# A change to a kernel

A Trainium2 kernel in Tile for eight cores. Each change is traced through the code before it is run; then its result is given, and at the end why.

## The inputs

From the reference program:

~~~python
kernel_name = 'mk_pixart_resid_d1_seqx_r8_b65e8d'
~~~

The reference program's inputs, by name, type and shape, before any split over the cores:

~~~text
x: bfloat16 [4, 512, 128]
ctx_1024: bfloat16 [4, 77, 128]
condB_tau: bfloat16 [4]
fside_BxS2_0: bfloat16 [4, 77]
L0_xcond_Wq: bfloat16 [128, 128]
L0_xcond_bq: bfloat16 [128]
L0_xcond_Wk: bfloat16 [128, 128]
L0_xcond_bk: bfloat16 [128]
L0_xcond_Wv: bfloat16 [128, 128]
L0_xcond_bv: bfloat16 [128]
L0_xcond_Wo: bfloat16 [128, 128]
L0_xcond_bo: bfloat16 [128]
L0_ffn_expert_sel: bfloat16 [64, 128]
L0_ffn_keys: bfloat16 [64, 128, 128]
L0_ffn_values: bfloat16 [64, 128, 128]
~~~

## The kernel

This version passes the check below. Lines that stand in the diff are not repeated here, as marked.

~~~python
import math
import concourse.tile as tile
from concourse import mybir, bass
from concourse.masks import make_identity
from concourse.libnrt import PhysicalAddress, get_dma_mask_from_physical, logical_to_physical_core_id
BF = mybir.dt.bfloat16
F32 = mybir.dt.float32
ACT = mybir.ActivationFunctionType
OP = mybir.AluOpType
AX = mybir.AxisListType
BATCH = ("core_a", "core_b")
KC = 8
NQ = 16
def input_shard_spec():
    return {
        "x": (BATCH, "hbm", None),
        "ctx_1024": (BATCH, None, None),
# ... lines 18 to 261 stand in the diff
                rank = arm.logical % 8
                base = arm.logical - rank
                pd = logical_to_physical_core_id(base, arm.node_id_4, trn_type="TRN2")
                pa = PhysicalAddress.from_phys(pd)
                msk = get_dma_mask_from_physical(arm.pa.phys, pd)
                cc.remote_dma(gath[:, rank], osb[:], remote_sem=recv, pid=pa.pnc, routing_id=pa.rid, dma_engine_mask=msk)
                if rank == 0:
                    tot = 0
                    for r in range(8):
                        pr = logical_to_physical_core_id(base + r, arm.node_id_4, trn_type="TRN2")
                        tot += get_dma_mask_from_physical(pr, pd).bit_count()
                    cc.wait_inc(recv, tot, acquire=[gath[:]])
        ov = out[:].flatten().rearrange("(r p j d) -> p r j d", r=8, p=128, j=2)
        nc.sync.dma_start(out=ov[:, 0:4], in_=gath[:, 0:4])
        nc.scalar.dma_start(out=ov[:, 4:8], in_=gath[:, 4:8])
~~~

## The check

Each version is built for the chip and then run in the instruction-level simulator with its race detector on. The run must end, and the outputs must be finite and agree with the reference within bounds. A version can fail by a data race, a semaphore race, a deadlock, NaN or inf, wrong values, a read of memory that it has not written, or a refusal by the build. The simulator fills memory that was never written with NaN and refuses most reads of bytes that still belong to an earlier tile. Tile gives a tile its slot at its first write; tiles of one tag take their slots in the order in which the code first writes them, while other ready work may be reordered; a deadlock over slots is found when the kernel is built.

## Change 1, to the kernel above

~~~diff
--- before.py
+++ after.py
@@ -18,244 +18,373 @@
         "condB_tau": (BATCH,),
         "fside_BxS2_0": (BATCH, None),
     }
+class Sched:
+    LAT = {"PE": 0.22, "ACT": 0.22, "DVE": 0.14, "POOL": 0.15, "SP": 2.1}
+    def __init__(self):
+        self.ops = []
+    def add(self, eng, dur, fn, deps=(), prio=0.0, lat=None, after=0.0, take=None, free=None):
+        op = dict(eng=eng if isinstance(eng, dict) else {eng: dur}, fn=fn, deps=[d for d in deps if d is not None],
+                  prio=prio, lat=lat, after=after, take=take, free=free, end=None, idx=len(self.ops))
+        self.ops.append(op)
+        return op
+    def run(self, slots):
+        free_at = {}
+        todo = list(self.ops)
+        slot_free = {k: [0.0] * n for k, n in slots.items()}
+        order = []
+        while todo:
+            best = None
+            for op in todo:
+                if any(d["end"] is None for d in op["deps"]):
+                    continue
+                ready = max([op["after"]] + [d["end"] for d in op["deps"]])
+                if op["take"]:
+                    if not slot_free[op["take"]]:
+                        continue
+                    ready = max(ready, min(slot_free[op["take"]]))
+                for e, dur in op["eng"].items():
+                    start = max(ready, free_at.get(e, 0.0))
+                    key = (start, op["prio"], dur, op["idx"])
+                    if best is None or key < best[0]:
+                        best = (key, op, e, dur, start)
+            assert best is not None, "schedule is stuck"
+            _, op, e, dur, start = best
+            free_at[e] = start + dur
+            op["end"] = start + dur + (self.LAT[e] if op["lat"] is None else op["lat"])
+            if op["take"]:
+                s = slot_free[op["take"]]
+                s.remove(min(s))
+            if op["free"]:
+                slot_free[op["free"]].append(op["end"])
+            op["on"] = e
+            op["start"] = start
+            order.append(op)
+            todo.remove(op)
+        order.sort(key=lambda o: o["start"])
+        for op in order:
+            op["fn"](op["on"])
+        return order
 def kernel(tc, ins, outs):
     nc = tc.nc
     out = outs[0]
     SC = 1.0 / math.sqrt(8.0)
+    S = Sched()
+    NSM, NH = 3, 4
     with tc.sbuf_pool(name="sb", bufs=1) as sb, tc.psum_pool(name="pacc", bufs=1) as pacc, \
-            tc.psum_pool(name="ph", bufs=4) as ph, tc.psum_pool(name="psm", bufs=2) as psm:
+            tc.psum_pool(name="ph", bufs=NH) as ph, tc.psum_pool(name="psm", bufs=NSM) as psm:
+        T = {}
         def hbank(name):
-            return ph.tile([128, 512], F32, name=name, tag="h")
+            T[name] = ph.tile([128, 512], F32, name=name, tag="h")
+            return T[name]
         def sbank(name, dt=F32):
-            return psm.tile([128, 512 if dt == F32 else 1024], dt, name=name, tag="s")
+            T[name] = psm.tile([128, 512 if dt == F32 else 1024], dt, name=name, tag="s")
+            return T[name]
+        def row(ap):
+            return ap.rearrange("(a b) -> a b", a=1)
         xs = sb.tile([128, 2, 128], BF, name="xs")
         ctx = sb.tile([77, 128], BF, name="ctx")
         wraw = {n: sb.tile([128, 128], BF, name="w" + n) for n in "qkvo"}
         sel = sb.tile([64, 128], BF, name="sel")
-        b64 = sb.tile([4, 64], BF, name="b64")
-        b128 = sb.tile([2, 128], BF, name="b128")
+        br = {n: sb.tile([1, 256 if n == "o" else 128], BF, name="b" + n) for n in "qkvo"}
         tau = sb.tile([1, 1], BF, name="tau")
         KA = sb.tile([73, 16, 77], BF, name="KA")
-        dl = sb.tile([65, 77], BF, name="dl")
-        nc.sync.dma_start(out=xs[:], in_=ins["x"][0].rearrange("(p j) d -> p j d", j=2))
-        nc.scalar.dma_start(out=ctx[:], in_=ins["ctx_1024"][0])
-        nc.sync.dma_start(out=wraw["k"][:], in_=ins["L0_xcond_Wk"][:])
-        nc.scalar.dma_start(out=wraw["q"][:], in_=ins["L0_xcond_Wq"][:])
-        nc.sync.dma_start(out=b64[0:2, :], in_=ins["L0_xcond_bq"][:].rearrange("(a b) -> a b", a=2))
-        nc.scalar.dma_start(out=b64[2:4, :], in_=ins["L0_xcond_bk"][:].rearrange("(a b) -> a b", a=2))
-        nc.sync.dma_start(out=dl[64:65, :], in_=ins["fside_BxS2_0"][:])
-        nc.scalar.dma_start(out=tau[:], in_=ins["condB_tau"][:].rearrange("(a b) -> a b", a=1))
-        nc.sync.dma_start(out=wraw["v"][:], in_=ins["L0_xcond_Wv"][:])
-        nc.sync.dma_start(out=wraw["o"][:], in_=ins["L0_xcond_Wo"][:])
-        nc.sync.dma_start(out=b128[0:1, :], in_=ins["L0_xcond_bo"][:].rearrange("(a b) -> a b", a=1))
-        nc.sync.dma_start(out=b128[1:2, :], in_=ins["L0_xcond_bv"][:].rearrange("(a b) -> a b", a=1))
-        nc.sync.dma_start(out=sel[:], in_=ins["L0_ffn_expert_sel"][:])
-        kch, vch = [], []
-        for c in range(64 // KC):
-            t = sb.tile([128, KC, 128], BF, name=f"kc{c}")
-            nc.sync.dma_start(out=t[:], in_=ins["L0_ffn_keys"][c * KC:(c + 1) * KC].rearrange("k d e -> d k e"))
-            kch.append(t)
-        for c in range(64 // KC):
-            t = sb.tile([128, KC, 128], BF, name=f"vc{c}")
-            nc.sync.dma_start(out=t[:], in_=ins["L0_ffn_values"][c * KC:(c + 1) * KC].rearrange("k d e -> d k e"))
-            vch.append(t)
-        nc.scalar.preload_act_table_set("natural_log_exp_and_others")
+        kch = [sb.tile([128, KC, 128], BF, name=f"kc{c}") for c in range(64 // KC)]
+        vch = [sb.tile([128, KC, 128], BF, name=f"vc{c}") for c in range(64 // KC)]
         ident = sb.tile([128, 128], BF, name="ident")
-        make_identity(nc, ident[:])
         eps = sb.tile([128, 1], F32, name="eps")
-        nc.gpsimd.memset(eps[:], 1e-5)
         ones = sb.tile([128, 128], BF, name="ones")
-        nc.gpsimd.memset(ones[:], 1.0)
+        mask8 = sb.tile([64, 8], BF, name="mask8")
+        hot8 = sb.tile([73, 16], BF, name="hot8")
         mask = sb.tile([64, 8, 77], BF, name="mask")
-        nc.gpsimd.memset(mask[:], 1.0)
-        nc.gpsimd.affine_select(out=mask[:], in_=mask[:], pattern=[[-8, 8], [0, 77]], compare_op=OP.is_ge,
-                                fill=0.0, base=0, channel_multiplier=1)
-        nc.gpsimd.affine_select(out=mask[:], in_=mask[:], pattern=[[8, 8], [0, 77]], compare_op=OP.is_ge,
-                                fill=0.0, base=7, channel_multiplier=-1)
-        nc.gpsimd.memset(KA[64:73, :, :], 0.0)
-        for g in range(2):
-            nc.gpsimd.affine_select(out=KA[64:73, g * 8:(g + 1) * 8, :], in_=KA[64:73, g * 8:(g + 1) * 8, :],
-                                    pattern=[[-1, 8], [0, 77]], compare_op=OP.not_equal, fill=1.0, base=-1,
-                                    channel_multiplier=1)
-        nc.gpsimd.tensor_copy(KA[64:65, :, :], dl[64:65, :].unsqueeze(1).to_broadcast([1, 16, 77]))
         VA = sb.tile([77, 16, 9], BF, name="VA")
-        nc.gpsimd.memset(VA[:, :, 8:9], 1.0)
         QA = [sb.tile([73, 2, 128], BF, name=f"QA{j}") for j in range(2)]
         NM = [sb.tile([128, 2, 73], BF, name=f"NM{j}") for j in range(2)]
-        for j in range(2):
-            nc.gpsimd.memset(QA[j][64:65, :, :], 1.0)
-            nc.gpsimd.memset(NM[j][:], 0.0)
-            nc.gpsimd.memset(NM[j][:, :, 64:65], 1.0)
         gath = sb.tile([128, 8, 2, 128], BF, name="gath")
-        nc.gpsimd.memset(gath[:], 0.0)
         mv = sb.tile([128, 2, 2], F32, name="mv")
         rstd = sb.tile([128, 2], F32, name="rstd")
         xc = [sb.tile([128, 128], BF, name=f"xc{j}") for j in range(2)]
         xn = [sb.tile([128, 128], BF, name=f"xn{j}") for j in range(2)]
         st = sb.tile([128, 2, 6], F32, name="st")
-        for j in range(2):
-            nc.vector.bn_stats(st[:, j, :], xs[:, j, :])
-            nc.vector.bn_aggr(mv[:, j, :], st[:, j, :])
-        nc.scalar.activation(rstd[:], mv[:, :, 1], ACT.Ln, bias=eps[:])
-        nc.scalar.activation(rstd[:], rstd[:], ACT.Exp, scale=-0.5)
-        for j in range(2):
-            nc.vector.tensor_scalar(xn[j][:], xs[:, j, :], mv[:, j, 0:1], rstd[:, j:j + 1], OP.subtract, OP.mult)
-            nc.vector.tensor_scalar(xc[j][:], xs[:, j, :], mv[:, j, 0:1], None, OP.subtract)
-        ctxT = sb.tile([128, 77], BF, name="ctxT")
-        wT = {n: sb.tile([128, 128], BF, name="wT" + n) for n in "qkvo"}
+        cw = sb.tile([128, 208], BF, name="cw")
+        wT = {n: sb.tile([128, 128], BF, name="wT" + n) for n in "qvo"}
         woC = sb.tile([128, 128], BF, name="woC")
         selT = sb.tile([128, 2, 64], BF, name="selT")
         xnT = [sb.tile([128, 128], BF, name=f"xnT{j}") for j in range(2)]
-        p = sbank("tA", BF)
-        nc.tensor.transpose(p[:, 0:77], ctx[:], ident[0:77, 0:77])
-        nc.tensor.transpose(p[:, 128:256], wraw["k"][:], ident[:])
-        nc.tensor.transpose(p[:, 256:384], wraw["q"][:], ident[:])
-        nc.vector.tensor_copy(ctxT[:], p[:, 0:77])
-        nc.scalar.copy(wT["k"][:], p[:, 128:256])
-        nc.scalar.copy(wT["q"][:], p[:, 256:384])
-        p = sbank("tB", BF)
-        for j in range(2):
-            nc.tensor.transpose(p[:, j * 128:(j + 1) * 128], xn[j][:], ident[:])
-            nc.scalar.copy(xnT[j][:], p[:, j * 128:(j + 1) * 128])
-        bc = sb.tile([2, 128], BF, name="bc")
-        bm = sb.tile([2, 1], F32, name="bm")
-        bqk = sb.tile([64, 4], F32, name="bqk")
-        bvo = sb.tile([128, 3], F32, name="bvo")
-        p = sbank("tC", BF)
-        nc.tensor.transpose(p[0:64, 0:4], b64[:], ident[0:4, 0:4])
-        nc.vector.tensor_copy(bqk[:], p[0:64, 0:4])
-        p = sbank("tau_p")
-        nc.tensor.matmul(p[:, 0:1], ones[0:1, :], tau[:], start=True, stop=True)
-        nc.vector.tensor_copy(bvo[:, 2:3], p[:, 0:1])
-        for g in range(2):
-            p = sbank(f"kp{g}")
-            nc.tensor.matmul(p[0:64, 0:77], wT["k"][:, g * 64:(g + 1) * 64], ctxT[:], start=True, stop=True)
-            nc.vector.scalar_tensor_tensor(KA[0:64, g * 8:(g + 1) * 8, :],
-                                           p[0:64, 0:77].unsqueeze(1).to_broadcast([64, 8, 77]),
-                                           bqk[:, 2 + g:3 + g], mask[:], OP.add, OP.mult)
-        for j in range(2):
-            p = sbank(f"qp{j}")
-            for g in range(2):
-                nc.tensor.matmul(p[0:64, g * 128:(g + 1) * 128], wT["q"][:, g * 64:(g + 1) * 64], xnT[j][:],
-                                 start=True, stop=True)
-                nc.vector.tensor_scalar(QA[j][0:64, g, :], p[0:64, g * 128:(g + 1) * 128], bqk[:, g:g + 1],
-                                        bvo[0:64, 2:3], OP.add, OP.mult)
-        p = sbank("tD", BF)
-        nc.tensor.transpose(p[:, 0:128], wraw["v"][:], ident[:])
-        nc.tensor.transpose(p[:, 128:256], wraw["o"][:], ident[:])
-        nc.tensor.transpose(p[:, 256:320], sel[:], ident[0:64, 0:64])
-        nc.scalar.copy(wT["v"][:], p[:, 0:128])
-        nc.scalar.copy(wT["o"][:], p[:, 128:256])
-        nc.scalar.copy(selT[:, 0, :], p[:, 256:320])
-        nc.scalar.mul(selT[:, 1, :], p[:, 256:320], -1.0)
+        cols = sb.tile([128, 2], F32, name="cols")
+        kb = sb.tile([64, 2, 77], BF, name="kb")
         wm = sb.tile([128, 1], F32, name="wm")
-        p = sbank("vp")
-        nc.tensor.matmul(p[0:77, 0:128], ctxT[:], wT["v"][:], start=True, stop=True)
-        nc.vector.tensor_copy(VA[:, :, 0:8], p[0:77, 0:128].rearrange("s (h e) -> s h e", e=8))
-        nc.vector.tensor_reduce(wm[:], wT["o"][:], AX.X, OP.add)
-        nc.vector.tensor_scalar(wm[:], wm[:], 1.0 / 128, None, OP.mult)
-        nc.vector.tensor_scalar(woC[:], wT["o"][:], wm[:], None, OP.subtract)
-        nc.vector.tensor_reduce(bm[:], b128[:], AX.X, OP.add)
-        nc.vector.tensor_scalar(bm[:], bm[:], 1.0 / 128, None, OP.mult)
-        nc.vector.tensor_scalar(bc[:], b128[:], bm[:], None, OP.subtract)
-        p = sbank("tE", BF)
-        nc.tensor.transpose(p[:, 0:2], bc[:], ident[0:2, 0:2])
-        nc.tensor.transpose(p[:, 2:4], b128[:], ident[0:2, 0:2])
-        nc.vector.tensor_copy(bvo[:, 0:1], p[:, 0:1])
-        nc.vector.tensor_copy(bvo[:, 1:2], p[:, 3:4])
-        acc = [pacc.tile([128, 512], F32, name=f"acc{j}") for j in range(2)]
+        bm = sb.tile([1, 1], F32, name="bm")
+        boC = sb.tile([1, 128], BF, name="boC")
+        acc = pacc.tile([128, 512], F32, name="acc")
         xcT = [sb.tile([128, 128], BF, name=f"xcT{j}") for j in range(2)]
         grow = [sb.tile([1, 64 * 128], BF, name=f"grow{j}") for j in range(2)]
         G = [[sb.tile([128, 16, 128], BF, name=f"G{j}_{c}") for c in range(4)] for j in range(2)]
+        R = [[sb.tile([128, 512], BF, name=f"R{j}_{q}") for q in range(NQ)] for j in range(2)]
+        osb = sb.tile([128, 2, 128], BF, name="osb")
+        ctxT = cw[:, 0:77]
+        def ld(dst, src, prio, dur=0.38, deps=(), lat=2.0, eng="SP"):
+            e = {"SP": nc.sync, "POOL": nc.gpsimd, "ACT": nc.scalar}[eng]
+            return S.add(eng, dur, lambda on: e.dma_start(out=dst, in_=src), deps=deps, prio=prio, lat=lat)
+        l_ctx = ld(ctx[:], ins["ctx_1024"][0], 0)
+        l_wk = ld(wraw["k"][:], ins["L0_xcond_Wk"][:], 1)
+        l_x = ld(xs[:], ins["x"][0].rearrange("(p j) d -> p j d", j=2), 2)
+        l_wq = ld(wraw["q"][:], ins["L0_xcond_Wq"][:], 3)
+        l_tau = ld(tau[:], row(ins["condB_tau"][:]), 4)
+        l_bk = ld(br["k"][:], row(ins["L0_xcond_bk"][:]), 5)
+        l_bq = ld(br["q"][:], row(ins["L0_xcond_bq"][:]), 6)
+        hot = []
+        l_wv = ld(wraw["v"][:], ins["L0_xcond_Wv"][:], 8)
+        l_wo = ld(wraw["o"][:], ins["L0_xcond_Wo"][:], 9)
+        l_k, l_v = [], []
+        l_k.append(ld(kch[0][:], ins["L0_ffn_keys"][0:KC].rearrange("k d e -> d k e"), 10, lat=3.5))
+        l_sel = ld(sel[:], ins["L0_ffn_expert_sel"][:], 11)
+        l_bv = ld(br["v"][:], row(ins["L0_xcond_bv"][:]), 12)
+        l_bo = S.add("SP", 0.38, lambda on: nc.sync.dma_start(
+            out=br["o"][:].rearrange("a (r d) -> a r d", r=2),
+            in_=row(ins["L0_xcond_bo"][:]).unsqueeze(1).to_broadcast([1, 2, 128])), prio=13)
+        for c in range(1, 64 // KC):
+            l_k.append(ld(kch[c][:], ins["L0_ffn_keys"][c * KC:(c + 1) * KC].rearrange("k d e -> d k e"), 14 + c, dur=1.46, lat=2.5))
+        for c in range(64 // KC):
+            l_v.append(ld(vch[c][:], ins["L0_ffn_values"][c * KC:(c + 1) * KC].rearrange("k d e -> d k e"), 30 + c, dur=1.46, lat=2.5))
+        nc.scalar.preload_act_table_set("natural_log_exp_and_others")
+        make_identity(nc, ident[:])
+        nc.gpsimd.memset(ones[:], 1.0)
+        nc.gpsimd.memset(hot8[64:73, :], 0.0)
+        for g in range(2):
+            nc.gpsimd.affine_select(out=hot8[64:73, g * 8:(g + 1) * 8], in_=hot8[64:73, g * 8:(g + 1) * 8], pattern=[[-1, 8]],
+                                    compare_op=OP.not_equal, fill=1.0, base=-1, channel_multiplier=1)
+        nc.gpsimd.memset(mask8[:], 1.0)
+        nc.gpsimd.affine_select(out=mask8[:], in_=mask8[:], pattern=[[-8, 8]], compare_op=OP.is_ge,
+                                fill=0.0, base=0, channel_multiplier=1)
+        nc.gpsimd.affine_select(out=mask8[:], in_=mask8[:], pattern=[[8, 8]], compare_op=OP.is_ge,
+                                fill=0.0, base=7, channel_multiplier=-1)
+        nc.gpsimd.memset(eps[:], 1e-5)
         for j in range(2):
+            nc.gpsimd.memset(QA[j][64:65, :, :], 1.0)
+            nc.gpsimd.memset(NM[j][:], 0.0)
+            nc.gpsimd.memset(NM[j][:, :, 64:65], 1.0)
+        nc.gpsimd.memset(VA[:, :, 8:9], 1.0)
+        nc.gpsimd.memset(gath[:], 0.0)
+        nc.vector.tensor_copy(KA[64:73, :, :], hot8[64:73, :].unsqueeze(2).to_broadcast([9, 16, 77]))
+        nc.scalar.copy(mask[:], mask8[:].unsqueeze(2).to_broadcast([64, 8, 77]))
+        l_dl = S.add("SP", 0.38, lambda on: nc.sync.dma_start(
+            out=KA[64:65, :, :], in_=ins["fside_BxS2_0"][:].unsqueeze(1).to_broadcast([1, 16, 77])), prio=7)
+        def add(eng, dur, fn, deps=(), prio=0.0, **kw):
+            return S.add(eng, dur, lambda on: fn(), deps=deps, prio=prio, **kw)
+        V, A, P = nc.vector, nc.scalar, nc.tensor
+        def f():
+            p = sbank("tA", BF)
+            P.transpose(p[:, 0:77], ctx[:], ident[0:77, 0:77])
+            P.transpose(p[:, 80:208], wraw["k"][:], ident[:])
+        o_cw0 = add("PE", 0.2, f, [l_ctx, l_wk], 0, take="s")
+        o_cw1 = add("ACT", 0.18, lambda: A.copy(cw[:, 0:77], T["tA"][:, 0:77]), [o_cw0], 0)
+        o_cw = add("DVE", 0.2, lambda: V.tensor_copy(cw[:, 80:208], T["tA"][:, 80:208]), [o_cw0, o_cw1], 0, free="s")
+        def f():
+            p = sbank("tQ", BF)
+            P.transpose(p[:, 0:128], wraw["q"][:], ident[:])
+        o = add("PE", 0.11, f, [l_wq], 0.5, take="s")
+        o_wq = add("ACT", 0.25, lambda: A.copy(wT["q"][:], T["tQ"][:, 0:128]), [o], 0.5, free="s")
+        def f():
+            p = sbank("tk")
+            P.matmul(p[:, 256:257], ones[0:1, :], tau[:], start=True, stop=True)
+            for g in range(2):
+                P.matmul(p[0:64, g * 77:(g + 1) * 77], cw[:, 80 + g * 64:80 + (g + 1) * 64], ctxT, start=True, stop=False)
+                P.matmul(p[0:64, g * 77:(g + 1) * 77], br["k"][:, g * 64:(g + 1) * 64], ones[0:1, 0:77], start=False, stop=True)
+        o = add("PE", 0.4, f, [o_cw, l_tau, l_bk], 0, take="s")
+        o_tau = add("DVE", 0.07, lambda: V.tensor_copy(cols[:, 0:1], T["tk"][:, 256:257]), [o], 0)
+        o_kb = add("DVE", 0.23, lambda: V.tensor_scalar(kb[:].rearrange("r g s -> r (g s)"), T["tk"][0:64, 0:154], cols[0:64, 0:1], None, OP.mult),
+                   [o, o_tau], 0, free="s")
+        o_ka = []
+        for g in range(2):
+            o_ka.append(add("DVE", 0.45, lambda g=g: V.tensor_tensor(
+                KA[0:64, g * 8:(g + 1) * 8, :], kb[:, g:g + 1, :].to_broadcast([64, 8, 77]), mask[:], OP.mult), [o_kb], 0.4 + g))
+        o_st = []
+        for j in range(2):
+            o1 = add("DVE", 0.2, lambda j=j: V.bn_stats(st[:, j, :], xs[:, j, :]), [l_x], 0.1)
+            o_st.append(add("DVE", 0.08, lambda j=j: V.bn_aggr(mv[:, j, :], st[:, j, :]), [o1], 0.1))
+        o = add("ACT", 0.25, lambda: A.activation(rstd[:], mv[:, :, 1], ACT.Ln, bias=eps[:]), o_st, 0)
+        o_rs = add("ACT", 0.25, lambda: A.activation(rstd[:], rstd[:], ACT.Exp, scale=-0.5), [o], 0)
+        def f():
+            p = sbank("tV", BF)
+            P.transpose(p[:, 0:128], wraw["v"][:], ident[:])
+        o = add("PE", 0.11, f, [l_wv], 6, take="s")
+        o = add("ACT", 0.25, lambda: A.copy(wT["v"][:], T["tV"][:, 0:128]), [o], 6, free="s")
+        def f():
+            p = sbank("vp")
+            P.matmul(p[0:77, 0:128], ctxT, wT["v"][:], start=True, stop=True)
+        o = add("PE", 0.11, f, [o], 6, take="s")
+        o_va = add("ACT", 0.25, lambda: A.copy(VA[:, :, 0:8], T["vp"][0:77, 0:128].rearrange("s (h e) -> s h e", e=8)), [o], 6, free="s")
+        def f():
+            p = sbank("tO", BF)
+            P.transpose(p[:, 0:128], wraw["o"][:], ident[:])
+        o = add("PE", 0.11, f, [l_wo], 7, take="s")
+        o_wo = add("ACT", 0.25, lambda: A.copy(wT["o"][:], T["tO"][:, 0:128]), [o], 7, free="s")
+        o = add("DVE", 0.2, lambda: V.tensor_reduce(wm[:], wT["o"][:], AX.X, OP.add), [o_wo], 7)
+        o = add("DVE", 0.07, lambda: V.tensor_scalar(wm[:], wm[:], 1.0 / 128, None, OP.mult), [o], 7)
+        o_woC = add("DVE", 0.16, lambda: V.tensor_scalar(woC[:], wT["o"][:], wm[:], None, OP.subtract), [o], 7)
+        o = add("DVE", 0.2, lambda: V.tensor_reduce(bm[:], br["o"][:, 0:128], AX.X, OP.add), [l_bo], 7)
+        o = add("DVE", 0.07, lambda: V.tensor_scalar(bm[:], bm[:], 1.0 / 128, None, OP.mult), [o], 7)
+        o_boC = add("DVE", 0.16, lambda: V.tensor_scalar(boC[:], br["o"][:, 0:128], bm[:], None, OP.subtract), [o], 7)
+        def f():
+            p = sbank("tb")
+            P.matmul(p[:, 0:1], br["v"][:], ones[0:1, 0:1], start=True, stop=True)
+        o = add("PE", 0.11, f, [l_bv], 7, take="s")
+        o_bv = add("DVE", 0.07, lambda: V.tensor_copy(cols[:, 1:2], T["tb"][:, 0:1]), [o], 7, free="s")
+        def f():
+            p = sbank("tS", BF)
+            P.transpose(p[:, 0:64], sel[:], ident[0:64, 0:64])
+        o = add("PE", 0.11, f, [l_sel], 7, take="s")
+        o1 = add("DVE", 0.14, lambda: V.tensor_copy(selT[:, 0, :], T["tS"][:, 0:64]), [o], 7)
+        o_sel = add("DVE", 0.14, lambda: V.tensor_scalar(selT[:, 1, :], T["tS"][:, 0:64], -1.0, None, OP.mult), [o, o1], 7, free="s")
+        o_acc = add("PE", 0.2, lambda: P.matmul(acc[:, 0:256], ones[0:1, :], br["o"][:], start=True, stop=False, skip_group_check=True),
+                    [l_bo], 8)
+        o_xcT, o_G = [], [[], []]
+        for j in range(2):
+            pr = 1.0 + j
+            o_xn = add("DVE", 0.22, lambda j=j: V.tensor_scalar(xn[j][:], xs[:, j, :], mv[:, j, 0:1], rstd[:, j:j + 1], OP.subtract, OP.mult),
+                       [o_rs], 0.2 + j * 0.1)
+            o_xc = add("DVE", 0.16, lambda j=j: V.tensor_scalar(xc[j][:], xs[:, j, :], mv[:, j, 0:1], None, OP.subtract), [o_rs], 7)
+            def f(j=j):
+                p = sbank(f"tx{j}", BF)
+                P.transpose(p[:, 0:128], xn[j][:], ident[:])
+            o = add("PE", 0.11, f, [o_xn], pr, take="s")
+            o_xnT = add("ACT", 0.25, lambda j=j: A.copy(xnT[j][:], T[f"tx{j}"][:, 0:128]), [o], pr, free="s")
+            def f(j=j):
+                p = sbank(f"qp{j}")
+                for g in range(2):
+                    P.matmul(p[0:64, g * 128:(g + 1) * 128], wT["q"][:, g * 64:(g + 1) * 64], xnT[j][:], start=True, stop=False)
+                    P.matmul(p[0:64, g * 128:(g + 1) * 128], br["q"][:, g * 64:(g + 1) * 64], ones[0:1, :], start=False, stop=True)
+            o = add("PE", 0.44, f, [o_xnT, o_wq, l_bq], pr, take="s")
+            o_q = add("ACT", 0.35, lambda j=j: A.copy(QA[j][0:64, :, :].rearrange("r g t -> r (g t)"), T[f"qp{j}"][0:64, 0:256]), [o], pr, free="s")
+            o_red = []
             for b in range(4):
                 g = b // 2
-                s1 = hbank(f"s1_{j}{b}")
-                nc.tensor.matmul(s1[:, 0:308], QA[j][0:65, g, :], KA[0:65, b * 4:(b + 1) * 4, :].rearrange("r h s -> r (h s)"),
-                                 start=True, stop=True)
-                o = 65 + (b % 2) * 4
-                nc.vector.tensor_reduce(NM[j][:, g, o:o + 4], s1[:, 0:308].rearrange("t (h s) -> t h s", s=77),
-                                        AX.X, OP.max, negate=True)
-            p = sbank(f"nmT{j}", BF)
-            for g in range(2):
-                nc.tensor.transpose(p[0:73, g * 128:(g + 1) * 128], NM[j][:, g, :], ident[:])
-                nc.vector.tensor_copy(QA[j][64:73, g, :], p[64:73, g * 128:(g + 1) * 128])
+                def f(j=j, b=b, g=g):
+                    s1 = hbank(f"s1_{j}{b}")
+                    P.matmul(s1[:, 0:308], QA[j][0:65, g, :], KA[0:65, b * 4:(b + 1) * 4, :].rearrange("r h s -> r (h s)"),
+                             start=True, stop=True)
+                o = add("PE", 0.26, f, [o_q, o_ka[g], l_dl], pr, take="h")
+                def f(j=j, b=b, g=g):
+                    c = 65 + (b % 2) * 4
+                    V.tensor_reduce(NM[j][:, g, c:c + 4], T[f"s1_{j}{b}"][:, 0:308].rearrange("t (h s) -> t h s", s=77),
+                                    AX.X, OP.max, negate=True)
+                o_red.append(add("DVE", 0.385, f, [o], pr, free="h"))
+            def f(j=j):
+                p = sbank(f"nmT{j}", BF)
+                for g in range(2):
+                    P.transpose(p[0:73, g * 128:(g + 1) * 128], NM[j][:, g, :], ident[:])
+            o = add("PE", 0.22, f, o_red, pr, take="s")
+            o_nm = add("ACT", 0.3, lambda j=j: A.copy(QA[j][64:73, :, :].rearrange("r g t -> r (g t)"), T[f"nmT{j}"][64:73, 0:256]), [o], pr, free="s")
             PT = sb.tile([77, 16, 128], BF, name=f"PT{j}")
-            av = sbank(f"av{j}")
+            o_e = []
             for b in range(4):
-                s2 = hbank(f"s2_{j}{b}")
-                for i in range(4):
-                    h = b * 4 + i
-                    nc.tensor.matmul(s2[0:77, i * 128:(i + 1) * 128], KA[:, h, :], QA[j][:, b // 2, :], start=True, stop=True)
-                nc.scalar.activation(PT[:, b * 4:(b + 1) * 4, :].rearrange("s h t -> s (h t)"), s2[0:77, :], ACT.Exp, scale=SC)
-                for i in range(4):
-                    h = b * 4 + i
-                    nc.tensor.matmul(av[:, h * 9:(h + 1) * 9], PT[:, h, :], VA[:, h, :], start=True, stop=True)
-            avv = av[:, 0:144].rearrange("t (h e) -> t h e", e=9)
+                def f(j=j, b=b):
+                    s2 = hbank(f"s2_{j}{b}")
+                    for i in range(4):
+                        h = b * 4 + i
+                        P.matmul(s2[0:77, i * 128:(i + 1) * 128], KA[:, h, :], QA[j][:, b // 2, :], start=True, stop=True)
+                o = add("PE", 0.4, f, [o_nm], pr, take="h")
+                o_e.append(add("ACT", 0.478, lambda j=j, b=b, PT=PT: A.activation(
+                    PT[:, b * 4:(b + 1) * 4, :].rearrange("s h t -> s (h t)"), T[f"s2_{j}{b}"][0:77, :], ACT.Exp, scale=SC), [o], pr, free="h"))
+            o_av = []
+            for b in range(4):
+                def f(j=j, b=b, PT=PT):
+                    if b == 0:
+                        sbank(f"av{j}")
+                    for i in range(4):
+                        h = b * 4 + i
+                        P.matmul(T[f"av{j}"][:, h * 9:(h + 1) * 9], PT[:, h, :], VA[:, h, :], start=True, stop=True)
+                o_av.append(add("PE", 0.15, f, [o_e[b], o_va] + o_av, pr, take="s" if b == 0 else None, lat=0.05 if b < 3 else 0.22))
             rc = sb.tile([128, 16], F32, name=f"rc{j}")
             at = sb.tile([128, 16, 8], BF, name=f"at{j}")
-            nc.vector.reciprocal(rc[:], avv[:, :, 8])
-            nc.vector.tensor_tensor(at[:], avv[:, :, 0:8], rc[:].unsqueeze(2).to_broadcast([128, 16, 8]), OP.mult)
-            p = sbank(f"atT_p{j}", BF)
-            nc.tensor.transpose(p[:, 0:128], at[:].rearrange("t h e -> t (h e)"), ident[:])
+            def avv(j=j):
+                return T[f"av{j}"][:, 0:144].rearrange("t (h e) -> t h e", e=9)
+            o = add("DVE", 0.17, lambda j=j, rc=rc, avv=avv: V.reciprocal(rc[:], avv(j)[:, :, 8]), o_av, pr)
+            o = add("DVE", 0.2, lambda j=j, rc=rc, at=at, avv=avv: V.tensor_tensor(
+                at[:], avv(j)[:, :, 0:8], rc[:].unsqueeze(2).to_broadcast([128, 16, 8]), OP.mult), [o], pr, free="s")
+            def f(j=j, at=at):
+                p = sbank(f"tat{j}", BF)
+                P.transpose(p[:, 0:128], at[:].rearrange("t h e -> t (h e)"), ident[:])
+            o = add("PE", 0.11, f, [o], pr, take="s")
             aT = sb.tile([128, 128], BF, name=f"aT{j}")
-            nc.vector.tensor_scalar(aT[:], p[:, 0:128], bvo[:, 1:2], None, OP.add)
-            p = sbank(f"x2p{j}")
-            nc.tensor.matmul(p[:, 0:128], woC[:], aT[:], start=True, stop=False)
-            nc.tensor.matmul(p[:, 0:128], xc[j][:], ident[:], start=False, stop=True)
-            nc.vector.tensor_scalar(xcT[j][:], p[:, 0:128], bvo[:, 0:1], None, OP.add)
+            o_aT = add("DVE", 0.19, lambda j=j, aT=aT: V.tensor_scalar(aT[:], T[f"tat{j}"][:, 0:128], cols[:, 1:2], None, OP.add),
+                       [o, o_bv], pr, free="s")
+            def f(j=j, aT=aT):
+                p = sbank(f"x2p{j}")
+                P.matmul(p[:, 0:128], xc[j][:], ident[:], start=True, stop=False)
+                P.matmul(p[:, 0:128], boC[:], ones[0:1, :], start=False, stop=False)
+                P.matmul(p[:, 0:128], woC[:], aT[:], start=False, stop=True)
+            o_x2 = add("PE", 0.32, f, [o_aT, o_woC, o_boC, o_xc], pr, take="s")
+            o = add("DVE", 0.2, lambda j=j: V.tensor_copy(xcT[j][:], T[f"x2p{j}"][:, 0:128]), [o_x2], pr)
+            o_xcT.append(o)
             sq = sb.tile([128, 128], BF, name=f"sq{j}")
-            nc.scalar.activation(sq[:], p[:, 0:128], ACT.Square, bias=bvo[:, 0:1])
-            lp = sbank(f"lp{j}")
-            nc.tensor.matmul(lp[:, 0:128], xcT[j][:], selT[:].rearrange("d a k -> d (a k)"), start=True, stop=True)
-            nc.tensor.matmul(lp[:, 128:129], sq[:], ones[:, 0:1], start=True, stop=True)
-            nc.tensor.matmul(acc[j][:, 0:128], aT[:], wT["o"][:], start=True, stop=False)
-            nc.tensor.matmul(acc[j][:, 0:128], ident[:], xs[:, j, :], start=False, stop=False)
-            nc.tensor.matmul(acc[j][:, 0:128], ones[0:1, :], b128[0:1, :], start=False, stop=False)
+            o_sq = add("ACT", 0.25, lambda j=j, sq=sq: A.activation(sq[:], T[f"x2p{j}"][:, 0:128], ACT.Square), [o_x2, o], pr, free="s")
+            def f(j=j, sq=sq):
+                lp = sbank(f"lp{j}")
+                P.matmul(lp[:, 0:128], xcT[j][:], selT[:].rearrange("d a k -> d (a k)"), start=True, stop=True)
+                P.matmul(lp[:, 128:129], sq[:], ones[:, 0:1], start=True, stop=True)
+            o_lp = add("PE", 0.2, f, [o_sq, o_xcT[j], o_sel], pr, take="s")
+            def f(j=j, aT=aT):
+                P.matmul(acc[:, j * 128:(j + 1) * 128], aT[:], wT["o"][:], start=False, stop=False, skip_group_check=True)
+                P.matmul(acc[:, j * 128:(j + 1) * 128], ident[:], xs[:, j, :], start=False, stop=False, skip_group_check=True)
+            o_acc = add("PE", 0.22, f, [o_aT, o_wo, o_acc], 20)
             lnv = sb.tile([128, 1], F32, name=f"lnv{j}")
             r2 = sb.tile([128, 1], F32, name=f"r2{j}")
             sg = sb.tile([128, 1], F32, name=f"sg{j}")
             E = sb.tile([128, 64], F32, name=f"E{j}")
             m8 = sb.tile([128, 8], F32, name=f"m8{j}")
             gt = sb.tile([128, 64], BF, name=f"gt{j}")
-            nc.scalar.activation(lnv[:], lp[:, 128:129], ACT.Ln, bias=eps[:], scale=1.0 / 128)
-            nc.scalar.activation(r2[:], lnv[:], ACT.Exp, scale=-0.5)
-            nc.scalar.activation(sg[:], lnv[:], ACT.Exp, scale=0.5)
-            nc.scalar.activation(E[:], lp[:, 64:128], ACT.Exp, scale=r2[:])
-            nc.vector.max(m8[:], lp[:, 0:64])
-            nc.vector.tensor_scalar(E[:], E[:], 1.0, sg[:], OP.add, OP.mult)
-            nc.vector.reciprocal(E[:], E[:])
-            nc.vector.scalar_tensor_tensor(gt[:], lp[:, 0:64], m8[:, 3:4], E[:], OP.is_ge, OP.mult)
-            p = sbank(f"gT_p{j}", BF)
-            nc.tensor.transpose(p[0:64, 0:128], gt[:], ident[:])
             gT = sb.tile([64, 128], BF, name=f"gT{j}")
-            nc.vector.tensor_copy(gT[:], p[0:64, 0:128])
-            nc.scalar.dma_start(out=grow[j][:].rearrange("a (k t) -> a k t", t=128), in_=gT[:])
+            o = add("ACT", 0.24, lambda j=j, lnv=lnv: A.activation(lnv[:], T[f"lp{j}"][:, 128:129], ACT.Ln, bias=eps[:], scale=1.0 / 128), [o_lp], pr)
+            o1 = add("ACT", 0.2, lambda lnv=lnv, r2=r2: A.activation(r2[:], lnv[:], ACT.Exp, scale=-0.5), [o], pr)
+            o2 = add("ACT", 0.2, lambda lnv=lnv, sg=sg: A.activation(sg[:], lnv[:], ACT.Exp, scale=0.5), [o], pr + 0.01)
+            o3 = add("ACT", 0.25, lambda j=j, E=E, r2=r2: A.activation(E[:], T[f"lp{j}"][:, 64:128], ACT.Exp, scale=r2[:]), [o1], pr)
+            om = add("DVE", 0.13, lambda j=j, m8=m8: V.max(m8[:], T[f"lp{j}"][:, 0:64]), [o_lp], pr)
+            o = add("DVE", 0.16, lambda E=E, sg=sg: V.tensor_scalar(E[:], E[:], 1.0, sg[:], OP.add, OP.mult), [o2, o3], pr)
+            o = add("DVE", 0.47, lambda E=E: V.reciprocal(E[:], E[:]), [o], pr)
+            o = add("DVE", 0.2, lambda j=j, gt=gt, m8=m8, E=E: V.scalar_tensor_tensor(gt[:], T[f"lp{j}"][:, 0:64], m8[:, 3:4], E[:], OP.is_ge, OP.mult),
+                    [o, om], pr, free="s")
+            def f(j=j, gt=gt):
+                p = sbank(f"tg{j}", BF)
+                P.transpose(p[0:64, 0:128], gt[:], ident[:])
+            o = add("PE", 0.11, f, [o], pr, take="s")
+            o = add("DVE", 0.13, lambda j=j, gT=gT: V.tensor_copy(gT[:], T[f"tg{j}"][0:64, 0:128]), [o], pr, free="s")
+            o = S.add("POOL", 0.1, lambda on, j=j, gT=gT: nc.scalar.dma_start(out=grow[j][:].rearrange("a (k t) -> a k t", t=128), in_=gT[:]), [o], pr, lat=2.5)
             for c in range(4):
-                nc.gpsimd.partition_broadcast(G[j][c][:].rearrange("p k t -> p (k t)"),
-                                              grow[j][:, c * 2048:(c + 1) * 2048], channels=128)
-        R = [[sb.tile([128, 512], BF, name=f"R{j}_{q}") for q in range(NQ)] for j in range(2)]
-        osb = sb.tile([128, 2, 128], BF, name="osb")
+                o = add("POOL", 1.374, lambda j=j, c=c: nc.gpsimd.partition_broadcast(
+                    G[j][c][:].rearrange("p k t -> p (k t)"), grow[j][:, c * 2048:(c + 1) * 2048], channels=128), [o], pr, lat=0.15)
+                o_G[j].append(o)
         def kslice(ch, k):
             return ch[k // KC][:, k % KC, :]
+        PEQ = 0.27
+        o_last = [None, None]
+        o_fin = []
         for j in range(2):
             for q in range(NQ):
-                h = hbank(f"h{j}_{q}")
-                for i in range(4):
-                    nc.tensor.matmul(h[:, i * 128:(i + 1) * 128], kslice(kch, q * 4 + i), xcT[j][:], start=True, stop=True)
-                if q % 4 == 3:
-                    nc.vector.tensor_scalar(R[j][q][:], h[:], 0.0, None, OP.max)
-                else:
-                    nc.scalar.activation(R[j][q][:], h[:], ACT.Relu)
-        for j in range(2):
-            for q in range(NQ):
-                g = G[j][q // 4][:, (q % 4) * 4:(q % 4) * 4 + 4, :].rearrange("p k t -> p (k t)")
-                nc.vector.tensor_tensor(R[j][q][:], R[j][q][:], g, OP.mult)
-                for i in range(4):
-                    k = q * 4 + i
-                    nc.tensor.matmul(acc[j][:, 0:128], R[j][q][:, i * 128:(i + 1) * 128], kslice(vch, k),
-                                     start=False, stop=(k == 63))
-            nc.vector.tensor_copy(osb[:, j, :], acc[j][:, 0:128])
+                def f(j=j, q=q):
+                    h = hbank(f"h{j}_{q}")
+                    for i in range(4):
+                        P.matmul(h[:, i * 128:(i + 1) * 128], kslice(kch, q * 4 + i), xcT[j][:], start=True, stop=True)
+                o = add("PE", PEQ, f, [o_xcT[j], l_k[q * 4 // KC]], 30 + j * 20 + q, take="h")
+                def f(on, j=j, q=q):
+                    if on == "ACT":
+                        A.activation(R[j][q][:], T[f"h{j}_{q}"][:], ACT.Relu)
+                    else:
+                        V.tensor_scalar(R[j][q][:], T[f"h{j}_{q}"][:], 0.0, None, OP.max)
+                o = S.add({"ACT": 0.478, "DVE": 0.6}, None, f, [o], 30 + j * 20 + q, free="h")
+                def f(j=j, q=q):
+                    g = G[j][q // 4][:, (q % 4) * 4:(q % 4) * 4 + 4, :].rearrange("p k t -> p (k t)")
+                    V.tensor_tensor(R[j][q][:], R[j][q][:], g, OP.mult)
+                o = add("DVE", 0.335, f, [o, o_G[j][q // 4]], 22 + j + q / 100)
+                def f(j=j, q=q):
+                    for i in range(4):
+                        k = q * 4 + i
+                        P.matmul(acc[:, j * 128:(j + 1) * 128], R[j][q][:, i * 128:(i + 1) * 128], kslice(vch, k),
+                                 start=False, stop=(k == 63), skip_group_check=True)
+                o_last[j] = add("PE", PEQ, f, [o, l_v[q * 4 // KC], o_acc, o_last[j]], 75 + j * 20 + q)
+            o_fin.append(add("DVE", 0.2, lambda j=j: V.tensor_copy(osb[:, j, :], acc[:, j * 128:(j + 1) * 128]), [o_last[j]], 0))
+        with tc.manual_schedule():
+            order = S.run({"s": NSM, "h": NH})
         with tc.collective(replica_groups=[list(range(8))], shared_outs=[gath[:]], sems=1) as cc:
             (recv,) = cc.sems
             for arm in tc.SwitchCoreId([mybir.EngineType.Pool], n=512):
~~~

### Trace

1. The hunks in order.
   - A `Sched` class: a host-side list scheduler over engines and the slot counts "s" and "h".
   - Pools: `psm` goes to 3 slots, `ph` stays at 4, and `acc` becomes one [128,512] tile for both j.
   - Loads: biases become [1,128] rows in `br`, with `br["o"]` at [1,256]. `dl` is dropped and its DMA goes to KA row 64.
   - `hot8` and `mask8` are small patterns that are then broadcast into KA[64:73] and `mask`.
   - Weights: ctxT and wT of k share `cw`; the biases enter through K=1 matmuls; tau moves from Q to `kb`.
   - Attention, gating and FFN become `add` calls, emitted by `S.run` under `tc.manual_schedule()`.

2. PSUM banks. A [128,512] F32 or [128,1024] BF tile fills 2 KiB, which is one bank. Banks before: 2 acc + 4 h + 2 s = 8. After: 1 + 4 + 3 = 8. The Trainium skill's PSUM page gives 8 banks per partition, so the pools fit exactly.

3. Can emission place a consumer before its producer? `ready` is the maximum of the dependencies' `end`, and `end = start + dur + latency` exceeds the producer's start. `order.sort(key=lambda o: o["start"])` therefore keeps each producer first. Each pick takes the least start, and anything newly enabled starts no earlier, so picks are monotone. Tracked tile accesses then supply the semaphores for whatever order is emitted.

4. Can the slots jam? Take "s" with 3 slots. tA is taken by `o_cw0` and freed by `o_cw`, which also depends on the other reader `o_cw1`. tk is freed by `o_kb`, after `o_tau`. x2p is freed by `o_sq`, which depends on the xcT copy. lp is freed by the `gt` operation; its dependencies reach Ln, both scale Exps, the E Exp and `V.max`, so all readers precede it. av is taken once at b == 0 and freed by the `at` multiply, after the reciprocal.
   Does a holder of "s" need another "s"? Between take and free, av needs `o_e[1..3]`, which use only "h". `o_va`, `o_sel` and `o_bv` are dependencies settled before the take of the tile that uses them. No holder waits on a second "s".
   For "h", s1 is freed by its reduce, s2 by its Exp, and h{j}_{q} by the relu into a private R tile. Each needs nothing else. At q = 0, 7 and 15 the relu depends only on its own matmuls. Tile takes slots from a free pool, so the modelled count matches. `schedule is stuck` cannot arise.

5. Closures. `add` binds `fn` per call, so redefining `f` is harmless. Loop lambdas carry `j=j, b=b, PT=PT, E=E` and so on. The relu `f(on, ...)` goes straight to `S.add`, which passes the engine. In the sort key, equal `idx` occurs only for ACT 0.478 against DVE 0.6, which differ in `dur`; `key < best[0]` compares only keys, which hold numbers, so no comparison reaches a dict.

6. KA rows. `hot8[64:73]` is zeroed, then gets 1.0 where p - 1 - i = 0: row 65+i, column i, for both groups. `V.tensor_copy(KA[64:73, :, :], ...)` spreads it over 77 columns with row 64 zero. The DMA `l_dl` overwrites row 64 and is traced after that copy, an overlap that Tile orders. s1 depends on `l_dl`. Rows 0:64 come from kb times mask; mask8 keeps 8i ≤ p ≤ 8i+7, the former mask. All KA rows are written before s2 reads `KA[:, h, :]`. hot8 rows 0:64 are never read.

7. Is the score unchanged? Before it was (q+bq)·tau against (k+bk). Now `kb = (k+bk)·tau`, and Q receives bq by `br["q"]` times ones. The product is equal apart from bf16 rounding at a different place, and the fside row stays unscaled as before.

8. Accumulation in tk. The tau column is written with start=True. Group g=0 at columns 0:77 is started, then its bias row added, and only afterwards does g=1 start. The PSUM page says that a starting matmul clears the bank's bits but not its data, so finished g=0 keeps its sum. The same order in qp{j} finishes columns 0:128 before 128:256 starts. x2p uses one start followed by two additions.

9. The shared acc bank is the place for wrong sums: does a second start clear j=0's bits? The only start=True is `P.matmul(acc[:, 0:256], ones[0:1, :], br["o"][:], start=True, ...)`. It sets bits on all 256 columns over 128 partitions with bo twice, from the repeated-source DMA. Every later matmul has start=False, and all depend on `o_acc`. In the j loop `o_acc` is rebound to a chained operation, so FFN additions follow both attention additions. The chain through `o_last[j]` puts k=63 last.

10. Does reading acc[:,0:128] for osb collide with PE writing acc[:,128:256]? It is the same bank on two engines, which the PSUM page calls a collision. Here both are one tensor, and Tile's bank-level tracker serializes any same-bank pair of two engines. It costs time only. Data at 0:128 is complete through `o_last[0]`.

11. Centering. x2p = xcᵀ + boC·1 + woC·aT, with boC = bo − mean(bo). Copying it to xcT and taking an unbiased Square match the old bias adds. bv comes from `br["v"]` times a 1×1 one into cols[:,1], and is added in aT. The signs in selT, the fourth maximum and the gating formula are unchanged.

12. Operand legality. DVE and ACT read PSUM; gpsimd touches only SBUF (hot8, mask8, memsets, broadcasts). All DMAs are between SBUF and DRAM or within SBUF. `tensor_tensor` inputs all start at partition 0. The `nmT` copy reads and writes from partition 64. The odd 77-column transpose zeroes only half-word 77 of tA; the k transpose begins at 80. The add reductions write F32 wm and bm.

13. Q tail. QA[j] row 64 holds 1.0 for s1. `o_nm` rewrites 64:73 only after all four reductions, hence after all s1 reads, with row 64 again 1.0 from NM column 64. `grow` is loaded from gT by a DMA on nc.scalar, emitted after the gT copy, and read by four broadcasts that depend on it. The final switch block is unchanged and reads an osb written for both j.

14. Weighing: no certain fault was found. The riskiest new access is the two-half acc bank, closed by the single start=True over `acc[:, 0:256]` on which all later additions depend. The residue is the undisplayed behaviour of `manual_schedule` and of `skip_group_check`. The forecast is a pass.

Verdict before the run: it passes the check (chance of passing: 82 in 100).

### Result

The version passed the check.

## Why change 1 passed

A near version read memory that it had not written, or went out of bounds:

~~~text
concourse.bass_interp.WorkerFailure: Worker process crashed during simulation: 1 (exit code 1), 2 (exit code 1), 3 (exit code 1), 4 (exit code 1), 5 (exit code 1), 6 (exit code 1), 7 (exit code 1), 8 (exit code 1)
Worker 1 raised RuntimeError: Attempt to read data for psum tensor tA_274 (id: 2) accessed memory that's partially uninitialized
(The other workers' errors are in this exception's `raised`, and on stderr.)
~~~

From that version to this one:

~~~diff
--- before.py
+++ after.py
@@ -178,5 +178,6 @@
             P.transpose(p[:, 80:208], wraw["k"][:], ident[:])
         o_cw0 = add("PE", 0.2, f, [l_ctx, l_wk], 0, take="s")
-        o_cw = add("DVE", 0.28, lambda: V.tensor_copy(cw[:], T["tA"][:, 0:208]), [o_cw0], 0, free="s")
+        o_cw1 = add("ACT", 0.18, lambda: A.copy(cw[:, 0:77], T["tA"][:, 0:77]), [o_cw0], 0)
+        o_cw = add("DVE", 0.2, lambda: V.tensor_copy(cw[:, 80:208], T["tA"][:, 80:208]), [o_cw0, o_cw1], 0, free="s")
         def f():
             p = sbank("tQ", BF)
~~~

The version breaks most easily at the packed tile tA. `P.transpose(p[:, 0:77], ctx[:], ident[0:77, 0:77])` and `P.transpose(p[:, 80:208], wraw["k"][:], ident[:])` leave columns 77:80 unwritten by any output pattern. Two copies keep it right: `A.copy(cw[:, 0:77], T["tA"][:, 0:77])` and `V.tensor_copy(cw[:, 80:208], T["tA"][:, 80:208])` read only written columns. The same three columns of `cw` stay unwritten, but its readers take `cw[:, 0:77]` as `ctxT` and 80:144 and 144:208 for the two groups, so none touches them.

The near version used one copy, `V.tensor_copy(cw[:], T["tA"][:, 0:208])`, which crosses the gap. Its message, a read of psum tensor `tA_274` that is "partially uninitialized", names that tile; this copy is the only differing read of it.

The deciding rule comes from the check: every byte that a copy out of PSUM reads must have been written, even if its value is never used. The Trainium skill's PSUM page says that an odd-count 2-byte transpose also zeroes the half-word after its last element; that would cover column 77 on a chip (not run), leaving 78 and 79. The host scheduler's slot count stays right, because `o_cw` carries `free="s"` and waits on `o_cw1`; the real slot is released by Tile after all accesses to the tile.

The trace in hindsight. The forecast was right, but the trace never tested the deciding gap. Step 4 counts both readers of tA and step 12 notes "the k transpose begins at 80"; neither tests whether a read covers 77:80, and step 14 ranks the acc bank riskier.

Step 4 is false in "No holder waits on a second "s"" and in placing `o_bv` before the take. The transpose into `tat{j}` takes its slot without `o_bv`; `o_aT`, which frees it, waits for `o_bv`, whose tile tb needs an "s" slot. Only tat0 and tat1 can wait so, two of three slots, leaving one for tb.

The pass settles step 14's doubt over `manual_schedule` and `skip_group_check` for the simulator.

To carry over. When several transposes are packed into one PSUM tile and evacuated, compare each copy's column range with the columns actually written, including padding between them. Then check that no later reader touches the columns left unwritten in the destination.
